# A change to a kernel

A Trainium2 kernel in Tile for eight cores. Each change is traced through the code before it is run; then its result is given, and at the end why.

## The inputs

From the reference program:

~~~python
kernel_name = 'mk_hybrid_d1_jaxref_r4_0144c8'
~~~

The reference program's inputs, by name, type and shape, before any split over the cores:

~~~text
L0_attn_a_x: bfloat16 [8, 1024, 256]
L0_attn_a_W_qkv: bfloat16 [768, 256]
L0_attn_a_b_qkv: bfloat16 [768]
L0_attn_a_W_o: bfloat16 [256, 256]
L0_attn_a_b_o: bfloat16 [256]
L0_attn_b_W_qkv: bfloat16 [256, 768]
L0_attn_b_W_out: bfloat16 [256, 256]
L0_attn_b_b_out: bfloat16 [256]
L0_ffn_w_gate: bfloat16 [704, 256]
L0_ffn_w_up: bfloat16 [704, 256]
L0_ffn_w_down: bfloat16 [256, 704]
~~~

## The kernel

This version passes the check below.

~~~python
import heapq
import numpy as np
import ml_dtypes
import concourse.bass as bass
from concourse import mybir
from contextlib import ExitStack
A = mybir.AluOpType
F = mybir.ActivationFunctionType
D = mybir.dt
AX = mybir.AxisListType
BF = ml_dtypes.bfloat16
NT = 8
FLOOR = 1e-12 * 16384.0
def input_shard_spec():
    return {"L0_attn_a_x": (("core_a", "core_b", "hbm"), None, None)}
def _tables():
    p = np.arange(128)
    parts = {}
    parts["ident"] = np.eye(128)
    g = p % 64 == 0
    ok_prev = (p[:, None] > p[None, :]) | g[:, None] | g[None, :]
    parts["prev"] = np.where(ok_prev, 0.0, -30000.0)
    inv = 1.0 / 10000.0 ** (np.arange(8, dtype=np.float32) / np.float32(8))
    ang = np.arange(1024, dtype=np.float32)[None, :] * inv[(p % 16) // 2][:, None].astype(np.float32)
    parts["cos"] = np.cos(ang.astype(np.float64))
    parts["sin"] = np.sin(ang.astype(np.float64))
    hh = p // 16
    parts["hm"] = np.repeat((hh[:, None] == np.arange(8)[None, :]).astype(float)[:, :, None], 2, axis=2).reshape(128, 16)
    m = np.arange(32)
    parts["selq"] = ((p[None, :] == 64 * (m % 2)[:, None])).astype(float)
    gm = (m // 2)[:, None] == np.arange(16)[None, :]
    parts["gm"] = np.repeat(gm.astype(float)[:, :, None], 17, axis=2).reshape(32, 272)
    parts = {k: np.concatenate([a, np.zeros((128 - a.shape[0], a.shape[1]))]) for k, a in parts.items()}
    off, o = {}, 0
    for k, v in parts.items():
        off[k] = (o, v.shape[1])
        o += v.shape[1]
    tab = np.concatenate(list(parts.values()), axis=1).astype(BF)
    f = np.zeros((128, 8), np.float32)
    f[:, 2] = np.where(g, -30000.0, 0.0)
    f[:, 3] = -0.5
    f[:, 4] = 0.5
    return tab, off, f
def kernel(tc, ins, outs):
    nc = tc.nc
    v, g, s, t = nc.vector, nc.gpsimd, nc.scalar, nc.tensor
    bf, f32, f16, u16 = D.bfloat16, D.float32, D.float16, D.uint16
    tabnp, off, fnp = _tables()
    tabd = nc.inline_tensor(tabnp)
    fd = nc.inline_tensor(fnp)
    groups = [list(range(8))]
    with ExitStack() as es:
        cst = es.enter_context(tc.sbuf_pool(name="cst", bufs=1))
        wk = es.enter_context(tc.sbuf_pool(name="wk", bufs=2))
        pp = es.enter_context(tc.sbuf_pool(name="pp", bufs=5))
        psS = es.enter_context(tc.psum_pool(name="psS", bufs=2))
        psT = es.enter_context(tc.psum_pool(name="psT", bufs=1))
        psO = es.enter_context(tc.psum_pool(name="psO", bufs=1))
        psF = es.enter_context(tc.psum_pool(name="psF", bufs=2))
        psA = es.enter_context(tc.psum_pool(name="psA", bufs=1))
        pid = nc.sync.partition_id()
        tab = cst.tile([128, tabnp.shape[1]], bf, name="tab")
        ftab = cst.tile([128, 8], f32, name="ftab")
        X = cst.tile([128, NT, 256], bf, name="X")
        xv = ins["L0_attn_a_x"][0].rearrange("(i p) d -> p i d", p=128)
        setup = cst.tile([128, 4480], bf, name="setup")
        gqf = setup[:]
        wqkv_a = gqf[:, 0:1536].rearrange("p (a b) -> p a b", b=256)
        wo_a = gqf[:, 1536:2048].rearrange("p (a b) -> p a b", b=256)
        wgu_s = gqf[0:88, 2048:2560].rearrange("p (a b) -> p a b", b=256)
        wdn_s = gqf[0:32, 2560:3264]
        wq = gqf[0:88, 3264:3776].rearrange("p (a b) -> p a b", b=256)
        wd = gqf[0:32, 3776:4480]
        brow = cst.tile([1, 768], bf, name="brow")
        bvc = cst.tile([128, 2], bf, name="bvc")
        boa = cst.tile([1, 256], bf, name="boa")
        bob = cst.tile([1, 256], bf, name="bob")
        wqkv_b = cst.tile([128, 2, 768], bf, name="wqkv_b")
        wout_b = cst.tile([128, 2, 256], bf, name="wout_b")
        def T(name):
            o, n = off[name]
            return tab[:, o:o + n]
        ident = T("ident")
        nc.sync.dma_start(out=X[:, 0:2], in_=xv[:, 0:2])
        nc.scalar.dma_start(out=tab[:, 0:128], in_=tabd[:, 0:128])
        nc.sync.dma_start(out=wqkv_a[:], in_=ins["L0_attn_a_W_qkv"][:].rearrange("(c p) k -> p c k", p=128))
        nc.scalar.dma_start(out=ftab[:], in_=fd[:, :])
        for k, nm in enumerate(("gate", "up")):
            src = ins["L0_ffn_w_" + nm][:].rearrange("(b j) k -> j b k", j=16)
            for jj in range(2):
                nc.sync.dma_start(out=wgu_s[44 * jj:44 * jj + 44, k, :], in_=src[bass.ds(pid * 2 + jj, 1), :, :])
        src = ins["L0_ffn_w_down"][:].rearrange("(b j) k -> j b k", j=16)
        for jj in range(2):
            nc.sync.dma_start(out=wdn_s[16 * jj:16 * jj + 16, :], in_=src[bass.ds(pid * 2 + jj, 1), :, :])
        nc.scalar.dma_start(out=wo_a[:], in_=ins["L0_attn_a_W_o"][:].rearrange("(c p) k -> p c k", p=128))
        bq = ins["L0_attn_a_b_qkv"]
        nc.scalar.dma_start(out=brow[:], in_=bq[:].unsqueeze(0))
        nc.scalar.dma_start(out=bvc[:], in_=bq[512:768].rearrange("(c p) -> p c", p=128))
        nc.scalar.dma_start(out=boa[:], in_=ins["L0_attn_a_b_o"][:].unsqueeze(0))
        nc.sync.dma_start(out=X[:, 2:8], in_=xv[:, 2:8])
        nc.scalar.dma_start(out=tab[:, 128:], in_=tabd[:, 128:])
        wb = ins["L0_attn_b_W_qkv"][:].rearrange("(b j) n -> j b n", j=16)
        for c in range(2):
            for j in range(8):
                eng = nc.scalar if j % 2 else nc.sync
                eng.dma_start(out=wqkv_b[16 * j:16 * j + 16, c, :], in_=wb[8 * c + j])
        nc.scalar.dma_start(out=wout_b[:], in_=ins["L0_attn_b_W_out"][:].rearrange("(c p) k -> p c k", p=128))
        nc.scalar.dma_start(out=bob[:], in_=ins["L0_attn_b_b_out"][:].unsqueeze(0))
        every = cst.tile([128, NT, 8, 256], bf, name="every")
        WA = cst.tile([128, 8, 544], bf, name="WA")
        ones = cst.tile([1, 128], bf, name="ones")
        v.memset(ones[:], 1.0)
        wqkvT = cst.tile([128, 2, 768], bf, name="wqkvT")
        woT = cst.tile([128, 2, 256], bf, name="woT")
        a_done = [False]
        cnt = [0]
        def pmA(shape, dt):
            return psS.tile(shape, dt, name="mS", tag="S")
        def pmB(shape, dt):
            return psA.tile(shape, dt, name="mA", tag="mA")
        def pmF(shape, dt):
            cnt[0] += 1
            if a_done[0] and cnt[0] % 2:
                return psS.tile(shape, dt, name="mFS", tag="S")
            return psF.tile(shape, dt, name="mF", tag="mF")
        def tr_weights(src, nch, dst):
            for c in range(2):
                for b in range(0, nch, 6):
                    n = min(6, nch - b)
                    ps = pmF([128, 1024], bf)
                    for q in range(n):
                        t.transpose(ps[:, 128 * q:128 * q + 128], src[:, b + q, 128 * c:128 * c + 128], ident)
                    nc.any.tensor_copy(dst[:, c, 128 * b:128 * (b + n)], ps[:, :128 * n])
        Va = cst.tile([128, NT, 16, 17], bf, name="Va")
        Vb = cst.tile([128, NT, 16, 17], bf, name="Vb")
        Ka = cst.tile([128, NT, 2, 128], bf, name="Ka")
        QmA = [cst.tile([128, 2, 8, 128], bf, name="QmA%d" % k) for k in range(2)]
        QmB = [cst.tile([128, 2, 8, 128], bf, name="QmB%d" % k) for k in range(2)]
        QKG = cst.tile([128, 4, NT, 16], bf, name="QKG")
        QKB = cst.tile([128, NT, 4, 128], bf, name="QKB")
        VG = cst.tile([128, 2, 8, 17], bf, name="VG")
        wsw = cst.tile([128, 2, 512], bf, name="wsw")
        def quant(dst, src, nb, P, k6, key, vj, rstd=None):
            am = wk.tile([128, nb], f32, name="am" + key)
            s2 = wk.tile([128, nb], f32, name="s2" + key)
            rs = wk.tile([128, nb], bf, name="rs" + key)
            sb = wk.tile([128, nb], bf, name="sb" + key)
            v16 = wk.tile([128, nb * 16], f16, name="v16" + key)
            v.tensor_reduce(am[:P], src, axis=AX.X, op=A.max, apply_absolute_value=True)
            if rstd is None:
                v.tensor_scalar(s2[:P], am[:P], 16384.0 / 6.0, 1e-12 * 16384.0 / k6, op0=A.mult, op1=A.max)
                g.tensor_scalar(sb[:P], am[:P], k6 * 16384.0 / 6.0, 1e-12 * 16384.0, op0=A.mult, op1=A.max)
            else:
                v.tensor_scalar(s2[:P], am[:P], 16384.0 / 6.0, rstd[1], op0=A.mult, op1=A.max)
                v.tensor_scalar(sb[:P], s2[:P], rstd[0], FLOOR, op0=A.mult, op1=A.mult)
            with nc.allow_low_precision(reason="bf16 block scales"):
                v.reciprocal(rs[:P], s2[:P])
            if vj:
                vv = v16[:P].rearrange("p (j b) -> p j b", b=nb)
                sj, dj = src.rearrange("p b j -> p j b"), dst.rearrange("p b j -> p j b")
                rb, sbb = rs[:P].unsqueeze(1).to_broadcast([P, 16, nb]), sb[:P].unsqueeze(1).to_broadcast([P, 16, nb])
            else:
                vv = v16[:P].rearrange("p (b j) -> p b j", j=16)
                sj, dj = src, dst
                rb, sbb = rs[:P].unsqueeze(2).to_broadcast([P, nb, 16]), sb[:P].unsqueeze(2).to_broadcast([P, nb, 16])
            yield 0.9
            v.tensor_tensor(vv, sj, rb, op=A.mult)
            vb = v16[:P].bitcast(u16)
            v.tensor_scalar(vb, vb, 255.0, None, op0=A.add)
            yield 0.8
            v.tensor_scalar(vb, vb, 0xFE00, None, op0=A.bitwise_and)
            v.tensor_tensor(dj, vv, sbb, op=A.mult)
            yield 0.8
        def run(gen):
            for _ in gen:
                pass
        share = cst.tile([128, 544], bf, name="share")
        def prep_ffn():
            for k in range(2):
                run(quant(wq[:, k].rearrange("p (j b) -> p b j", b=16),
                          wgu_s[:, k].rearrange("p (b j) -> p b j", j=16), 16, 88, 1.0, "x2", False))
            ps = pmF([128, 1024], bf)
            for k in range(2):
                for kc in range(2):
                    q = 2 * k + kc
                    t.transpose(ps[:, 88 * q:88 * q + 88], wq[:, k, 128 * kc:128 * kc + 128], ident[:88, :88])
            nc.any.tensor_copy(share[:, 0:352], ps[:, 0:352])
            run(quant(wd[:].rearrange("p (j b) -> p b j", b=44), wdn_s[:].rearrange("p (b j) -> p b j", j=16), 44, 32, 1.0, "h2", False))
            ps = pmF([128, 1024], bf)
            for kc in range(6):
                P = 128 if kc < 5 else 64
                t.transpose(ps[:P, 32 * kc:32 * kc + 32], wd[:, 128 * kc:128 * kc + P], ident[:32, :32])
            nc.any.tensor_copy(share[:, 352:512], ps[:, 0:160])
            nc.any.tensor_copy(share[0:64, 512:544], ps[0:64, 160:192])
            g.memset(share[64:128, 512:544], 0.0)
        def wgu_rhs(k, c, hf):
            o = 176 * k + 88 * c
            return WA[:, 4 * hf:4 * hf + 4, o:o + 88]
        def wdn_rhs(kc, P, natural):
            w = WA[:P, :, 352 + 32 * kc:352 + 32 * kc + 32]
            if natural:
                return w.rearrange("p r (two b) -> p b r two", b=16)
            return w
        def perm(ap):
            return ap.rearrange("p (b j) -> p j b", j=16)
        def ln_stats(x, key):
            st = wk.tile([128, 6], f32, name="st" + key)
            mv = wk.tile([128, 2], f32, name="mv" + key)
            rr = wk.tile([128, 2], f32, name="rr" + key)
            v.bn_stats(st[:], x)
            v.bn_aggr(mv[:], st[:])
            n = 2 if key[0] == "f" else 1
            v.tensor_scalar(mv[:, 1:2], mv[:, 1:2], 1e-5, None, op0=A.add)
            g.tensor_tensor(rr[:, 0:n], mv[:, 1:2].to_broadcast([128, n]), ftab[:, 3:3 + n], op=A.pow)
            return mv, rr
        def transpose2(src, key, pm):
            ps = pm([128, 1024], bf)
            for c in range(2):
                t.transpose(ps[:, 128 * c:128 * c + 128], src[:, 128 * c:128 * c + 128], ident)
            xT = wk.tile([128, 2, 128], bf, name="xT" + key)
            nc.any.tensor_copy(xT[:].rearrange("p a b -> p (a b)"), ps[:, 0:256])
            return xT
        def attn_block(i, j, Qm, Kt, Vt, O, mask, first, last, lane):
            pend = pends[lane]
            def mm1(r):
                S = s_bank(lane)
                c, hh = r // 2, 4 * (r % 2)
                if mask == "prev":
                    t.matmul(S[:], ident, T(mask).unsqueeze(1).to_broadcast([128, 4, 128]), start=True, stop=False)
                t.matmul(S[:], Kt(j, c), Qm[:, c, hh:hh + 4, :], start=(mask != "prev"), stop=True)
                P = pp.tile([128, 4, 128], bf, name="P" + lane, tag="P" + lane)
                s.activation(P[:].rearrange("p a b -> p (a b)"), S[:].rearrange("p a b -> p (a b)"), F.Exp, scale=0.25)
                if mask == "diag":
                    g.affine_select(out=P[:], in_=P[:], pattern=[[0, 4], [1, 128]], base=0, channel_multiplier=-1,
                                    compare_op=A.is_ge, fill=0.0)
                return P
            def mm2(r, P):
                for q in range(4):
                    h = 4 * r + q
                    t.matmul(O[:, h, :], P[:, q, :], Vt[:, j, h, :], start=(first and r == 0 and q == 0),
                             stop=last, skip_group_check=True)
            for r in range(4):
                P = mm1(r)
                yield 0.5
                pend.append((mm2, r, P))
                while len(pend) > 3:
                    f, rr_, PP = pend.pop(0)
                    f(rr_, PP)
        pends = {"A": [], "B": []}
        def s_bank(lane):
            if lane == "A":
                return psS.tile([128, 4, 128], f32, name="S", tag="S")
            return psT.tile([128, 4, 128], f32, name="SB", tag="SB")
        def flush(lane):
            pend = pends[lane]
            while pend:
                f, rr_, PP = pend.pop(0)
                f(rr_, PP)
        def diag_q(Qm, Q):
            for h in range(8):
                nc.sync.dma_start(out=Qm[16 * h:16 * h + 16, :, h, :], in_=Q[16 * h:16 * h + 16])
        def finish_attn(O, wT, bias, xres, dst, key, pm):
            rc = wk.tile([128, 16], f32, name="rc" + key)
            v.reciprocal(rc[:], O[:, :, 16])
            on = wk.tile([128, 16, 16], bf, name="on" + key)
            v.tensor_tensor(on[:], O[:, :, 0:16], rc[:].unsqueeze(2).to_broadcast([128, 16, 16]), op=A.mult)
            yield 0.8
            oT = transpose2(on[:].rearrange("p a b -> p (a b)"), "o" + key, pm)
            yield 0.8
            ps = pm([128, 512], f32)
            o = ps[:, 0:256]
            t.matmul(o, ones[:], perm(bias[:]), start=True, stop=False)
            t.matmul(o, ident, xres, start=False, stop=False)
            for c in range(2):
                t.matmul(o, oT[:, c], perm(wT[:, c, :]), start=False, stop=(c == 1))
            nc.any.tensor_copy(dst[:], o)
            yield 0.8
        ba = cst.tile([1, 256], bf, name="ba")
        def A_prep(i):
            xn = wk.tile([128, 256], bf, name="xna")
            mv, rr = ln_stats(X[:, i, :], "a")
            v.tensor_scalar(xn[:], X[:, i, :], mv[:, 0:1], rr[:, 0:1], op0=A.subtract, op1=A.mult)
            xT = transpose2(xn[:], "a", pmA)
            Q = wk.tile([128, 2, 128], bf, name="Qa")
            ps = pmA([128, 512], f32)
            for m in range(4):
                o = ps[:, 128 * m:128 * m + 128]
                if m < 2:
                    t.matmul(o, brow[:, 128 * m:128 * m + 128], ones[:], start=True, stop=False)
                for c in range(2):
                    t.matmul(o, wqkvT[:, c, 128 * m:128 * m + 128], xT[:, c], start=(m >= 2 and c == 0), stop=(c == 1))
            nc.any.tensor_copy(Q[:].rearrange("p a b -> p (a b)"), ps[:, 0:256])
            nc.any.tensor_copy(Ka[:, i].rearrange("p a b -> p (a b)"), ps[:, 256:512])
            diag_q(QmA[i % 2], Q)
            ps = pmA([128, 512], f32)
            for c in range(2):
                t.matmul(ps[:, 0:256], xT[:, c], wqkvT[:, c, 512:768], start=(c == 0), stop=(c == 1))
            nc.any.tensor_copy(Va[:, i, :, 0:16], ps[:, 0:256].rearrange("p (h d) -> p h d", d=16))
        def A_stage(i, x1):
            O = psO.tile([128, 16, 17], f32, name="OA", tag="OA")
            order = [i] + list(range(i))
            for k, j in enumerate(order):
                yield from attn_block(i, j, QmA[i % 2], lambda j, c: Ka[:, j, c, :], Va, O, "diag" if j == i else None, k == 0, k == i, "A")
                if k == 0 and i + 1 < NT:
                    A_prep(i + 1)
            flush("A")
            yield from finish_attn(O, woT, ba, perm(X[:, i, :]), x1, "a", pmA)
        def F_stage(x1, dst, last, key):
            mv, rr = ln_stats(x1[:], "f" + key)
            xc = wk.tile([128, 256], bf, name="xc" + key)
            v.tensor_scalar(xc[:], x1[:], mv[:, 0:1], 1.0 / FLOOR, op0=A.subtract, op1=A.mult)
            yield 1.2
            xq = wk.tile([128, 256], bf, name="xq" + key)
            yield from quant(xq[:].rearrange("p (j b) -> p b j", b=16), xc[:].rearrange("p (j b) -> p b j", b=16), 16, 128,
                             1.0, "x" + key, True, rstd=(rr[:, 0:1], rr[:, 1:2]))
            xT = transpose2(xq[:], "f" + key, pmF)
            yield 0.8
            h = wk.tile([128, 704], bf, name="h" + key)
            for hf in range(2):
                pg = pmF([128, 512], f32)
                pu = pmF([128, 512], f32)
                for k, ps in ((0, pg), (1, pu)):
                    for c in range(2):
                        t.matmul(ps[:, 0:352], xT[:, c], wgu_rhs(k, c, hf), start=(c == 0), stop=(c == 1))
                th = wk.tile([128, 352], bf, name="th" + key)
                s.activation(th[:], pg[:, 0:352], F.Tanh, scale=0.5)
                a = wk.tile([128, 352], f32, name="aa")
                v.scalar_tensor_tensor(a[:], th[:], 1.0, pg[:, 0:352], op0=A.add, op1=A.mult)
                v.tensor_tensor(h[:, 352 * hf:352 * hf + 352], a[:], pu[:, 0:352], op=A.mult)
                yield 1.8
            hq = wk.tile([128, 704], bf, name="hq" + key)
            yield from quant(hq[:].rearrange("p (j b) -> p b j", b=44), h[:].rearrange("p (j b) -> p b j", b=44), 44, 128, 0.5, "h" + key, True)
            ps = pmF([128, 1024], bf)
            for kc in range(6):
                P = 128 if kc < 5 else 64
                t.transpose(ps[:P, 128 * kc:128 * kc + 128], hq[:, 128 * kc:128 * kc + P], ident)
            hT = wk.tile([128, 6, 128], bf, name="hT" + key)
            nc.any.tensor_copy(hT[:, 0:5].rearrange("p a b -> p (a b)"), ps[:, 0:640])
            nc.any.tensor_copy(hT[0:64, 5], ps[0:64, 640:768])
            yield 1.2
            ps = pmF([128, 512], f32)
            o = ps[:, 0:256]
            t.matmul(o, ident, x1[:].rearrange("p (j b) -> p b j", b=16) if last else x1[:], start=True, stop=False)
            for kc in range(6):
                P = 128 if kc < 5 else 64
                t.matmul(o, hT[:P, kc], wdn_rhs(kc, P, last), start=False, stop=(kc == 5))
            nc.any.tensor_copy(dst[:], o)
            yield 1.4
        def B_stage(i, x2, x3):
            xn = wk.tile([128, 256], bf, name="xnb")
            mv, rr = ln_stats(x2[:], "b")
            v.tensor_scalar(xn[:], x2[:], mv[:, 0:1], rr[:, 0:1], op0=A.subtract, op1=A.mult)
            yield 1.8
            xT = transpose2(xn[:], "b", pmB)
            yield 0.8
            m1 = wk.tile([128, 4, 128], bf, name="m1")
            m2 = wk.tile([128, 4, 128], bf, name="m2")
            for w, md, tb in ((wqkv_b, m1, "cos"), (wsw, m2, "sin")):
                ps = pmB([128, 512], f32)
                for m in range(4):
                    for c in range(2):
                        t.matmul(ps[:, 128 * m:128 * m + 128], w[:, c, 128 * m:128 * m + 128], xT[:, c], start=(c == 0), stop=(c == 1))
                v.tensor_tensor(md[:], ps[:].rearrange("p (a b) -> p a b", b=128),
                                T(tb)[:, 128 * i:128 * i + 128].unsqueeze(1).to_broadcast([128, 4, 128]), op=A.mult)
                yield 0.8
            QK = QKB[:, i]
            v.tensor_tensor(QK, m1[:], m2[:], op=A.add)
            diag_q(QmB[i % 2], QK[:, 0:2])
            gl = QK.rearrange("p m (a b) -> p m a b", b=64)[:, :, :, 0]
            hm = T("hm").rearrange("p (h two) -> p h two", two=2)
            for m in range(4):
                g.tensor_tensor(QKG[:, m, i, :].rearrange("p (h two) -> p h two", two=2),
                                gl[:, m].unsqueeze(1).to_broadcast([128, 8, 2]), hm, op=A.mult)
            ps = pmB([128, 512], f32)
            for c in range(2):
                t.matmul(ps[:, 0:256], xT[:, c], wqkv_b[:, c, 512:768], start=(c == 0), stop=(c == 1))
            nc.any.tensor_copy(Vb[:, i, :, 0:16], ps[:, 0:256].rearrange("p (h d) -> p h d", d=16))
            yield 1.5
            if i < 6:
                for h in range(8):
                    nc.sync.dma_start(out=VG[16 * i + 2 * h:16 * i + 2 * h + 2, :, h, :],
                                      in_=Vb[0:128:64, i].rearrange("p (c h) d -> p c h d", c=2)[:, :, h, :])
            O = psO.tile([128, 16, 17], f32, name="OB", tag="OB")
            Q = QK[:, 0:2]
            kb = lambda j, c: QKB[:, j, 2 + c, :]
            yield from attn_block(i, i, QmB[i % 2], kb, Vb, O, "diag", True, i == 0, "B")
            if i >= 1:
                yield from attn_block(i, i - 1, QmB[i % 2], kb, Vb, O, "prev", False, i == 1, "B")
            flush("B")
            if i >= 2:
                n = i - 1
                ps = pmB([128, 512], f32)
                for c in range(2):
                    t.matmul(ps[:16 * n, 128 * c:128 * c + 128], QKG[:, 2 + c, 0:n].rearrange("p a b -> p (a b)"), Q[:, c], start=True, stop=True)
                Pg = wk.tile([128, 2, 128], bf, name="Pg")
                s.activation(Pg[:16 * n].rearrange("p a b -> p (a b)"), ps[:16 * n, 0:256], F.Exp, scale=0.25)
                yield 0.5
                ps = pmB([128, 512], f32)
                for j in range(n):
                    for c in range(2):
                        t.matmul(ps[:, 32 * j + 16 * c:32 * j + 16 * c + 16], QKB[:, j, 2 + c], QKG[:, c, i, :], start=True, stop=True)
                Pq = wk.tile([128, 6, 32], bf, name="Pq")
                s.activation(Pq[:, 0:n].rearrange("p a b -> p (a b)"), ps[:, 0:32 * n], F.Exp, scale=0.25, bias=ftab[:, 2:3])
                for c in range(2):
                    t.matmul(O[:, 8 * c:8 * c + 8, :].rearrange("p a b -> p (a b)"), Pg[:16 * n, c],
                             VG[:16 * n, c].rearrange("p a b -> p (a b)"), start=False, stop=False, skip_group_check=True)
                yield 0.5
                ps = pmB([128, 512], f32)
                for j in range(n):
                    t.matmul(ps[0:32, 0:272], Pq[:, j], Vb[:, j].rearrange("p a b -> p (a b)"), start=(j == 0), stop=(j == n - 1))
                og = wk.tile([32, 272], bf, name="og")
                v.tensor_tensor(og[:], ps[0:32, 0:272], T("gm")[0:32], op=A.mult)
                yield 0.8
                t.matmul(O[:].rearrange("p a b -> p (a b)"), T("selq")[0:32], og[:], start=False, stop=True, skip_group_check=True)
            yield from finish_attn(O, wout_b, bob, x2[:], x3, "b", pmB)
        g.memset(Va[:, :, :, 16:17], 1.0)
        for q in QmA:
            v.memset(q[:], 0.0)
        tr_weights(wqkv_a, 6, wqkvT)
        tr_weights(wo_a, 2, woT)
        ps = pmF([128, 512], f32)
        for c in range(2):
            t.matmul(ps[0:1, 0:256], bvc[:, c:c + 1], woT[:, c, :], start=(c == 0), stop=(c == 1))
        v.tensor_tensor(ba[:], ps[0:1, 0:256], boa[:], op=A.add)
        def setup_b():
            g.memset(Vb[:, :, :, 16:17], 1.0)
            g.memset(QKG[:], 0.0)
            for q in QmB:
                g.memset(q[:], 0.0)
            g.memset(VG[:], 0.0)
            for c in range(2):
                we = wqkv_b[:, c, 0:512].rearrange("p (a two) -> p a two", two=2)
                se = wsw[:, c].rearrange("p (a two) -> p a two", two=2)
                g.tensor_scalar(se[:, :, 0], we[:, :, 1], -1.0, 0.0, op0=A.mult, op1=A.add)
                g.tensor_scalar(se[:, :, 1], we[:, :, 0], 1.0, 0.0, op0=A.mult, op1=A.add)
        with tc.collective(replica_groups=groups, shared_outs=[every[:], WA[:]], sems=NT + 1) as cc:
            A_prep(0)
            prep_ffn()
            cc.remote_dma_broadcast_einops(WA[:], share[:], remote_sem=cc.sems[NT], repeat="R p f -> S p R f")
            cc.wait_inc(cc.sems[NT], 16, acquire=[WA[:]])
            x1s = {}
            def A_lane():
                for i in range(NT):
                    x1 = wk.tile([128, 256], bf, name="x1", bufs=8)
                    x1s[i] = x1
                    yield from A_stage(i, x1)
                    yield ("done", i)
                    if i == 0:
                        setup_b()
                a_done[0] = True
            def chain(i):
                x2 = wk.tile([128, 256], bf, name="x2")
                yield from F_stage(x1s[i], x2, False, "1")
                x3 = wk.tile([128, 256], bf, name="x3")
                yield from B_stage(i, x2, x3)
                x4 = wk.tile([128, 256], bf, name="x4")
                yield from F_stage(x3, x4, True, "2")
                cc.remote_dma_broadcast_einops(every[:, i], x4[:], remote_sem=cc.sems[i], repeat="R p f -> S p R f")
                cc.wait_inc(cc.sems[i], 16, acquire=[every[:, i]])
                nc.sync.dma_start(out=outs[0][:, 128 * i:128 * i + 128, :].rearrange("r p f -> p r f"), in_=every[:, i])
            heap = [(0.0, 0, A_lane())]
            seq = 1
            endt = {}
            while heap:
                now, _, gen = heapq.heappop(heap)
                try:
                    dt = next(gen)
                except StopIteration:
                    continue
                if isinstance(dt, tuple):
                    heapq.heappush(heap, (now + 8.0, seq, chain(dt[1])))
                    seq += 1
                    dt = 0.0
                heapq.heappush(heap, (now + dt, seq, gen))
                seq += 1
~~~

## The check

Each version is built for the chip and then run in the instruction-level simulator with its race detector on. The run must end, and the outputs must be finite and agree with the reference within bounds. A version can fail by a data race, a semaphore race, a deadlock, NaN or inf, wrong values, a read of memory that it has not written, or a refusal by the build. The simulator fills memory that was never written with NaN and refuses most reads of bytes that still belong to an earlier tile. Tile gives a tile its slot at its first write; tiles of one tag take their slots in the order in which the code first writes them, while other ready work may be reordered; a deadlock over slots is found when the kernel is built.

## Change 1, to the kernel above

~~~diff
--- before.py
+++ after.py
@@ -449,16 +449,17 @@
                         setup_b()
                 a_done[0] = True
             def chain(i):
-                x2 = wk.tile([128, 256], bf, name="x2")
+                x2 = wk.tile([128, 256], bf, name="x2", bufs=8)
                 yield from F_stage(x1s[i], x2, False, "1")
-                x3 = wk.tile([128, 256], bf, name="x3")
+                x3 = wk.tile([128, 256], bf, name="x3", bufs=4)
                 yield from B_stage(i, x2, x3)
-                x4 = wk.tile([128, 256], bf, name="x4")
+                x4 = wk.tile([128, 256], bf, name="x4", bufs=3)
                 yield from F_stage(x3, x4, True, "2")
                 cc.remote_dma_broadcast_einops(every[:, i], x4[:], remote_sem=cc.sems[i], repeat="R p f -> S p R f")
                 cc.wait_inc(cc.sems[i], 16, acquire=[every[:, i]])
                 nc.sync.dma_start(out=outs[0][:, 128 * i:128 * i + 128, :].rearrange("r p f -> p r f"), in_=every[:, i])
-            heap = [(0.0, 0, A_lane())]
+            lane_a = A_lane()
+            heap = [(0.0, 0, lane_a)]
             seq = 1
             endt = {}
             while heap:
@@ -471,5 +472,7 @@
                     heapq.heappush(heap, (now + 8.0, seq, chain(dt[1])))
                     seq += 1
                     dt = 0.0
+                if gen is not lane_a and not a_done[0]:
+                    dt *= 2.5
                 heapq.heappush(heap, (now + dt, seq, gen))
                 seq += 1
~~~

### Trace

1. Hunks in order.
   - `x2` gets `bufs=8`, `x3` `bufs=4`, `x4` `bufs=3`, in pool `wk` (default 2); each slot is 512 bytes.
   - The A generator is named `lane_a` so the loop can identify it.
   - `dt *= 2.5` stretches every chain yield until `a_done`. No shape or semaphore index changes. Tags whose code order can move: `OB`, `PB`, `SB`, the `wk` tags, `QmB[i % 2]`, and list `pends["B"]`.

2. Space. Growth is 6·512 + 2·512 + 512 = 4608 bytes. The `cst` tiles sum to about 113.6 kB, `wk` with the growth to about 69 kB, `pp` to 10,240. That is about 193 kB against roughly 213 kB usable (the Trainium skill's SBUF page: 224 KiB less 16 KiB scratch). This closes.

3. Chain starts. A_stage(i) lasts 2(i+1)+2.4, so "done" falls at 4.4, 10.8, 19.2, 29.6, 42, 56.4, 72.8, 91.2. Chains start 8 later: 12.4, 18.8, 27.2, 37.6, 50, 64.4, 80.8, 99.2. `a_done` is set at 91.2, and stretching ends there.

4. Is a row of `QKB`, `Vb` or `VG` read before its chain wrote it? F_stage is 13.2 units and B_stage before attention 5.7, so attention starts at start + 47.25 when stretched: T0=59.65, T1=66.05, T2=74.45, T3=84.85. Chain 4 crosses 91.2: F ends 83, then 87.5, 89.5, 91.5, 92.3, 93.8, so T4=93.8. Likewise T5=101.0, T6=106.45, T7=118.1. Order is kept, and row i is written before attention i. No overtaking.

5. Does `QmB` get overwritten early? Chain i+2 calls `diag_q` 1.5 units before its T: chain 2 at 70.7, while chain 0 finished its scores by 64.65; chain 3 at 81.1 against chain 1's 76.05; chain 4 at 92.3 against chain 2's 84.45. This closes.

6. `OB` has one slot and `pend` is shared by all chains. Chain 1 attends over 66.05–76.05, and chain 2 begins at 74.45, so they overlap. By hand (d, p = chain 1 diag, prev; e = chain 2):
   - 74.45: e0 scores. 74.8: p2 appended, d3 popped, p3 scores; pend = p0,p1,p2.
   - 75.7: e0 appended, p0 popped; e1 scores.
   - 76.05: p3 appended, p1 popped; pend = p2,e0,p3. `flush("B")` emits p2, e0, p3, then chain 1's finish reads O1.

   So O2's first write is coded before O1's last matmuls and its read.

7. Does that cause a deadlock? e0 waits for O1's slot. O1's release needs p3, `v.reciprocal(rc[:], O[:, :, 16])` and the `on` multiply. p3 uses a P tile whose exp was coded at 74.8, before e1's, and it needs nothing from e0. Ready work may pass a blocked first write, so p3 can run and O1 is released. `PB` live tiles then are at most p2, e0, p3, e1 plus p1: within five slots. `SB` was taken by p3 before e1. `rcb` and `onb` have two slots, with only chain 0's earlier use. There is no cycle.

8. Values in that overlap? `mm2` closes over its own O, Vt and flags. For O1 the order p2, p3 holds; for O2 e0 is first and carries `start=(first and r == 0 and q == 0)`, with later ones following. The PSUM page says `first_mm` clears the bank's bits; O2 takes the bank only after O1's release, so O1 loses nothing.

9. Other `OB` pairs. Chain 0 reads O at 64.65, O1 is first written 71.05. Chain 2 flushes at 84.45 before T3=84.85 and reads O at 88.95; O3 is first written 89.85. Chain 3 flushes 93.35, T4=93.8; it reads O at 95.15, O4 is first written 95.8. Later gaps are wider. None overlaps.

10. Two-slot `wk` tags. The longest stretched life in F_stage is `h1`, about 9, against a sum of two start gaps of 14.8: at most two live. `xTf1` lives 6.5, `xTb` about 6. `psF`, `psA` tiles do not live across yields. `x3` lives e.g. 68.65–95.95, 80.05–99.4, 92.95–105.5, 96.75 on: four, and the fifth comes at 101.2, after two ended. `x2` has a slot per chain. This closes.

11. Broadcasts of `x4` still run chain by chain with `cc.sems[i]` for each i, so no semaphore is shared anew.

12. Weighing: the riskiest spot is e0 coded ahead of p3 with one `OB` slot; it closes because p3 and `v.reciprocal(rc[:], O[:, :, 16])` need nothing from e0. A deadlock there is the remaining doubt. The forecast is a pass.

Verdict before the run: it passes the check (chance of passing: 72 in 100).

### Result

The version passed the check.

## Why change 1 passed

A near version deadlocked:

~~~text
concourse.bass_interp.DeadlockException: Deadlock detected!
Tile x2_923 (needed by I-1767, BassInstAnyTensorCopy from kernel.py::347) is waiting for a slot of tag 'x2' (without tag= or offset=, a tile's tag is its name) of pool 'wk' (bufs=2); all of that tag's slots are held by x2_565, x2_722.
Tile mF_2386 (needed by I-2387, InstMatmult from kernel.py::219) is waiting for a slot of tag 'mF' (without tag= or offset=, a tile's tag is its name) of pool 'psF' (bufs=2); all of that tag's slots are held by mF_1759, mF_2165.
[cut]
~~~

From that version to this one:

~~~diff
--- before.py
+++ after.py
@@ -450,9 +450,9 @@
                 a_done[0] = True
             def chain(i):
-                x2 = wk.tile([128, 256], bf, name="x2")
+                x2 = wk.tile([128, 256], bf, name="x2", bufs=8)
                 yield from F_stage(x1s[i], x2, False, "1")
-                x3 = wk.tile([128, 256], bf, name="x3")
+                x3 = wk.tile([128, 256], bf, name="x3", bufs=4)
                 yield from B_stage(i, x2, x3)
-                x4 = wk.tile([128, 256], bf, name="x4")
+                x4 = wk.tile([128, 256], bf, name="x4", bufs=3)
                 yield from F_stage(x3, x4, True, "2")
                 cc.remote_dma_broadcast_einops(every[:, i], x4[:], remote_sem=cc.sems[i], repeat="R p f -> S p R f")
~~~

The easy place to break is `x2` meeting the one-slot tag `mA` (`psA`, `bufs=1`). Under `dt *= 2.5`, chains 0, 1 and 2 first write `x2` at 41.9, 48.3 and 56.7, but chain 0 last reads its own at 68.65, in `t.matmul(o, ident, xres, ...)` of `finish_attn`. Three are live at once.

With two slots, chain 2's copy waits for chain 0. Yet chain 2's `transpose2(xn[:], "b", pmB)` comes at 64.7, before chain 0's `mA` tiles at 66.65 and 68.65. The check's stated rule is that tiles of one tag are first written in code order. So chain 0's `mA` waits for chain 2's, which needs the blocked `x2`: a cycle. The message shows x2_923 waiting while x2_565 and x2_722 hold both slots; the `mA` link is traced from the code, since the message is cut.

mF_1759 is likely the PSUM result the blocked copy must read, and mF_2165 likely chain 3's counterpart, written at 67.1; they fill `psF`.

`bufs=8` gives each chain its own `x2`, so the cycle cannot form. The kernel before the change was protected by its timing: chain 0's last read falls at 34.9 and chain 2's write at 39.0. Raising `x2` alone was not run.

On a chip. No chip run of this version is shown, and a pass in the simulator leaves that open.

The trace in hindsight. The forecast was right. Step 10 closed the decisive place with "`x2` has a slot per chain", but never followed what two slots would do through `mA`; step 12 named `OB` as the riskiest spot instead. That `OB` doubt, with e0 coded ahead of p3, is settled for the build and simulator by the pass.

Step 10 is false in "The longest stretched life in F_stage is `h1`, about 9": from the first write at 11.25 to the `v.tensor_tensor(vv, sj, rb, ...)` after the quant's first yield at 22.5 is 11.25. It still fits under 14.8. Step 1's list of tags whose code order can move is incomplete: it leaves out `mA`, `mF` and, once `a_done` is set, `S`, which the chains also write, and `mA` is the tag through which two slots of `x2` deadlock. Step 7's "Ready work may pass a blocked first write" rests on the stated scheduling rule. No step rested on left-out lines.

To carry over. When a change in generator timing moves code order, recount each tag's live tiles against its slots, and check whether a blocked first write sits ahead, in a one-slot PSUM tag, of the very work that would release its slot.
